# A change to a kernel

A Trainium2 kernel in Tile for eight cores. Each change is traced through the code before it is run; then its result is given, and at the end why.

## The inputs

From the reference program:

~~~python
kernel_name = 'mk_recurrent_d2_jaxref_r8_8caf19'
~~~

The reference program's inputs, by name, type and shape, before any split over the cores:

~~~text
L0_attn_x: bfloat16 [16, 256, 128]
L0_attn_W_w: bfloat16 [384, 128]
L0_attn_W_b: bfloat16 [384]
L0_attn_proj_w: bfloat16 [128, 128]
L0_attn_proj_b: bfloat16 [128]
L0_attn_ln_g: bfloat16 [128]
L0_attn_ln_b: bfloat16 [128]
L0_attn_rpb: bfloat16 [511, 16]
L0_ffn_gate_W: bfloat16 [128, 8]
L0_ffn_gate_b: bfloat16 [8]
L0_ffn_W1: bfloat16 [8, 128, 512]
L0_ffn_b1: bfloat16 [8, 512]
L0_ffn_W2: bfloat16 [8, 512, 128]
L0_ffn_b2: bfloat16 [8, 128]
L1_attn_W_Q: bfloat16 [128, 128]
L1_attn_W_K: bfloat16 [128, 128]
L1_attn_W_V: bfloat16 [128, 128]
L1_ffn_Wr: bfloat16 [128, 8]
L1_ffn_rb: bfloat16 [8]
L1_ffn_W1: bfloat16 [8, 128, 256]
L1_ffn_W2: bfloat16 [8, 256, 128]
L1_ffn_W3: bfloat16 [8, 128, 256]
L1_ffn_Ws1: bfloat16 [128, 256]
L1_ffn_Ws2: bfloat16 [256, 128]
L1_ffn_Ws3: bfloat16 [128, 256]
~~~

## The kernel

This version passes the check below. Parts that the changes do not touch are left out, as marked.

~~~python
import numpy as np
import ml_dtypes
from contextlib import ExitStack
import concourse.bass as bass
import concourse.tile as tile
from concourse import mybir
F32 = mybir.dt.float32
F16 = mybir.dt.float16
BF = mybir.dt.bfloat16
AF = mybir.ActivationFunctionType
ALU = mybir.AluOpType
AX = mybir.AxisListType
PERM = np.arange(256).reshape(128, 2).T.reshape(256)
def input_shard_spec():
    return {"L0_attn_x": (("core_a", "core_b", "hbm"), None, None)}
def _constants():
    p = np.arange(128)
    ident = np.eye(128, dtype=np.float32)
    flip = np.eye(128, dtype=np.float32)[::-1].copy()
    upper = (p[:, None] <= p[None, :]).astype(np.float32)
    cb1 = np.concatenate([ident, flip, upper], axis=1).astype(ml_dtypes.bfloat16)
    n = PERM.astype(np.float64)
    decay = 0.9 ** np.abs(n[:, None] - n[None, :])
    decay = decay.reshape(2, 128, 256).transpose(1, 0, 2).reshape(128, 512).astype(ml_dtypes.bfloat16)
    d = 128
    scale_vec = (np.arange(0, d, 2, dtype=np.float64) + 0.4 * d) / (1.4 * d)
    power = np.arange(256, dtype=np.float64) / 512.0
    scale = scale_vec[None, :] ** power[:, None]
    inv_freq = 1.0 / 10000.0 ** (np.arange(64, dtype=np.float64) / 64)
    sinus = np.arange(256, dtype=np.float64)[:, None] * inv_freq[None, :]
    rep = lambda a: np.repeat(a, 2, axis=-1).T[:, PERM]
    tabs = [np.cos(sinus) * scale, np.sin(sinus) * scale, np.cos(sinus) / scale, np.sin(sinus) / scale]
    tabs = np.concatenate([rep(a) for a in tabs], axis=1).astype(np.float16)
    iota = (np.arange(1024) + 1.0).astype(np.float16).reshape(1, 1024)
    masks = np.stack([((p % 32) // 8 == m) for m in range(4)], axis=1)
    prior = np.broadcast_to(np.arange(8, 0, -1), (128, 8))
    eoff = np.broadcast_to(128 * np.arange(8), (128, 8))
    scol = p[:, None] + 1 + 128 * np.arange(8)[None, :]
    cf = np.concatenate([masks, prior, eoff, scol], axis=1).astype(np.float32)
    blk = (np.arange(1024)[None, :] // 128 == np.arange(8)[:, None]).astype(ml_dtypes.bfloat16)
    return cb1, decay, tabs, iota, cf, blk
def kernel(tc, ins, outs):
    nc = tc.nc
    out = outs[0]
    ins = {k: v[tuple(slice(None) for _ in v.shape)] for k, v in ins.items()}
    consts = [nc.inline_tensor(a, name=n) for a, n in zip(_constants(), ("c_b", "c_decay", "c_tabs", "c_iota", "c_f", "c_blk"))]
    cb_d, decay_d, tabs_d, iota_d, cf_d, blk_d = consts
    with ExitStack() as st:
        st.enter_context(nc.allow_non_contiguous_dma(reason="small parameter loads"))
        st.enter_context(nc.allow_low_precision(reason="bf16 activations"))
        wp = st.enter_context(tc.tile_pool(name="weights", bufs=1))
        sp = st.enter_context(tc.tile_pool(name="work", bufs=2))
        dp = st.enter_context(tc.tile_pool(name="dram", bufs=1, space=bass.MemoryType.DRAM))
        pbig = st.enter_context(tc.tile_pool(name="pbig", bufs=2, space=bass.MemoryType.PSUM))
        pps = st.enter_context(tc.tile_pool(name="pps", bufs=4, space=bass.MemoryType.PSUM))
        def big():
            return pbig.tile([128, 1024], F32, name="big", tag="big")
        def ps(dt=F32):
            return pps.tile([128, 512 if dt == F32 else 1024], dt, name="ps", tag="ps")
        V, S, G, T = nc.vector, nc.scalar, nc.gpsimd, nc.tensor
# ... lines 61 to 64 left out
        xs = [wp.tile([128, 2, 128], BF, name=f"xs{b}") for b in range(2)]
        cb = wp.tile([128, 384], BF, name="cb")
        ident, flip, upper = cb[:, 0:128], cb[:, 128:256], cb[:, 256:384]
        ww = wp.tile([128, 3, 128], BF, name="ww")
        rp = wp.tile([128, 2, 16], BF, name="rp")
        cf = wp.tile([128, 28], F32, name="cf")
        hm, prior, eoff, scol = cf[:, 0:4], cf[:, 4:12], cf[:, 12:20], cf[:, 20:28]
        wb3 = wp.tile([128, 3], BF, name="wb3")
        gw = wp.tile([128, 8], BF, name="gw")
        iot = wp.tile([128, 1024], F16, name="iot")
        pw = wp.tile([128, 128], BF, name="pw")
        rowp = wp.tile([128, 128], BF, name="rowp")
        blk = wp.tile([128, 1024], BF, name="blk")
        b1 = wp.tile([128, 512], BF, name="b1")
        w1 = wp.tile([128, 8, 512], BF, name="w1")
        w2 = wp.tile([128, 8, 4, 128], BF, name="w2")
        b2 = wp.tile([128, 1024], BF, name="b2")
        wq = wp.tile([128, 128], BF, name="wq")
        wk = wp.tile([128, 128], BF, name="wk")
        wv = wp.tile([128, 128], BF, name="wv")
        wr = wp.tile([128, 8], BF, name="wr")
        tabs = wp.tile([128, 1024], F16, name="tabs")
        dec = wp.tile([128, 512], BF, name="dec")
        m1 = wp.tile([128, 9, 256], BF, name="m1")
        m3 = wp.tile([128, 9, 256], BF, name="m3")
        m2 = wp.tile([128, 9, 2, 128], BF, name="m2")
        EB = wp.tile([128, 16, 256], BF, name="EB")
        erd = dp.tile([16, 384], BF, name="erd")
        ER = wp.tile([16, 384], BF, name="ER")
        qtab, ktab = tabs[:, 0:512], tabs[:, 512:1024]
        decay = dec[:].rearrange("p (a k) -> p a k", a=2)
        EBv = EB[:].rearrange("p (jj a mm b) q -> p jj a mm b q", jj=2, a=2, mm=2)
        def bcast_load(q, name, src, n):
            t = wp.tile([128, n], BF, name=name)
            q(out=t[:], in_=src.rearrange("(o d) -> o d", o=1).broadcast_to([128, n]))
            return t
        MS = tc.manual_schedule
        ET = mybir.EngineType
        with MS(engines={ET.SP}):
            ld(out=xs[0][:], in_=x_d[0].rearrange("(p i) d -> p i d", i=2))
            ld(out=xs[1][:], in_=x_d[1].rearrange("(p i) d -> p i d", i=2))
# ... lines 106 to 112 left out
        with MS(engines={ET.SP}):
# ... lines 114 to 116 left out
        ones = wp.tile([128, 128], BF, name="ones")
        V.memset(ones[:], 1.0)
        fl = wp.tile([128, 69], BF, name="fl")
        nhalf = wp.tile([128, 4], F32, name="nhalf")
        G.memset(nhalf[:], -0.5)
        def stats(srcs, tag):
            n = len(srcs)
            st6 = sp.tile([128, n, 6], F32, name="st6", tag=tag + "6")
            mv = sp.tile([128, n, 2], F32, name="mv", tag=tag + "mv")
            rs = sp.tile([128, n], F32, name="rs", tag=tag + "rs")
            for i in range(n):
                V.bn_stats(out=st6[:, i, :], in_=srcs[i])
            for i in range(n):
                V.bn_aggr(out=mv[:, i, :], in_=st6[:, i, :])
            ve = sp.tile([128, n], F32, name="ve", tag=tag + "ve")
            V.tensor_scalar_add(out=ve[:], in0=mv[:, :, 1], scalar1=1e-5)
            G.tensor_tensor(out=rs[:], in0=ve[:], in1=nhalf[:, 0:n], op=ALU.pow)
            return mv, rs
        def normalise(dsts, srcs, mv, rs):
            for i, (dst, src) in enumerate(zip(dsts, srcs)):
                V.tensor_scalar(out=dst, in0=src, scalar1=mv[:, i, 0:1], scalar2=rs[:, i : i + 1], op0=ALU.subtract, op1=ALU.mult)
        two = lambda t: [t[:, i, :] for i in range(2)]
        def evac(eng, dst, src):
            if eng == "v":
                V.tensor_copy(out=dst, in_=src)
            else:
                S.copy(out=dst, in_=src)
        def trans(dst, srcs, eng="v", perm=None):
            p = ps(BF)
            n = len(srcs)
            for i, s in enumerate(srcs):
                T.transpose(p[:, i * 128 : (i + 1) * 128], s, ident if perm is None else perm)
            evac(eng, dst, p[:, 0 : n * 128])
        def trans_nat(dst, srcs, eng, perm=None):
            p = ps(BF)
            for i, s in enumerate(srcs):
                T.transpose(p[:, i * 128 : (i + 1) * 128], s, ident if perm is None else perm)
            evac(eng, dst.rearrange("d (p i) -> d i p", i=2), p[:, 0:256].rearrange("d (i p) -> d i p", i=2))
        bc3 = lambda t, n: t.rearrange("p (o e) -> p o e", o=1).broadcast_to([128, n, 8])
        bl3 = lambda t, n: t.rearrange("p (i o) -> p i o", o=1).broadcast_to([128, n, 8])
        def first_max(lv, n, dst, tag):
            mx = sp.tile([128, n], F32, name="mx", tag=tag + "mx")
            V.reduce_max(out=mx[:], in_=lv, axis=AX.X)
            eq = sp.tile([128, n, 8], F32, name="eq", tag=tag + "eq")
            V.tensor_tensor(out=eq[:], in0=lv, in1=bl3(mx[:], n), op=ALU.is_equal)
            V.tensor_mul(out=eq[:], in0=eq[:], in1=bc3(prior, n))
            pm = sp.tile([128, n], F32, name="pm", tag=tag + "pm")
            V.reduce_max(out=pm[:], in_=eq[:], axis=AX.X)
            V.tensor_tensor(out=dst, in0=eq[:], in1=bl3(pm[:], n), op=ALU.is_equal)
        start_order = MS(engines={ET.DVE, ET.Activation, ET.Pool, ET.PE})
        start_order.__enter__()
        isq = float(1.0 / np.sqrt(128.0))
        G.memset(ER[:, 0:128], 0.0)
        G.memset(fl[:, 68:69], 1.0)
        vs = [wp.tile([128, 2, 16, 9], BF, name=f"vs{b}") for b in range(2)]
        xT = [wp.tile([128, 256], BF, name=f"xT{b}") for b in range(2)]
        xn = [wp.tile([128, 2, 128], BF, name=f"xn{b}") for b in range(2)]
        xnT = [wp.tile([128, 256], BF, name=f"xnT{b}") for b in range(2)]
        xnR = [wp.tile([128, 256], BF, name=f"xnR{b}") for b in range(2)]
        qT = [wp.tile([128, 256], BF, name=f"qT{b}") for b in range(2)]
        km = [[wp.tile([128, 256], BF, name=f"km{m}_{b}") for m in range(4)] for b in range(2)]
        h0 = wp.tile([128, 4, 1024], BF, name="h0")
        scr = wp.tile([128, 1], F32, name="scr")
        S.activation(out=scr[:], in_=ones[:, 0:1], func=AF.Exp)
# ... lines 181 to 193 left out
        gc = wp.tile([128, 8], F32, name="gc")
        V.scalar_tensor_tensor(out=gc[:], in0=gps[:, 0:8], scalar=-1.0 / 128, in1=gw[:], op0=ALU.mult, op1=ALU.add)
        wbf = wp.tile([128, 3], F32, name="wbf")
        V.tensor_copy(out=wbf[:], in_=wb3[:])
        gh = wp.tile([128, 2, 8], BF, name="gh")
        V.tensor_copy(out=gh[:, 0, :], in_=gc[:])
        normalise(two(xn[0]), two(xs[0]), mv0[0], rs0[0])
        V.tensor_sub(out=gh[:, 1, :], in0=gc[:], in1=gh[:, 0, :])
        normalise(two(xn[1]), two(xs[1]), mv0[1], rs0[1])
        kbm = wp.tile([128, 4], F32, name="kbm")
        V.tensor_scalar_mul(out=kbm[:], in0=hm, scalar1=wbf[:, 1:2])
        wT = wp.tile([128, 384], BF, name="wT")
# ... lines 206 to 210 left out
        for i in range(4):
            for k in range(2):
                T.matmul(lps[:, i * 8 : i * 8 + 8], lhsT=xT[i // 2][:, (i % 2) * 128 : (i % 2) * 128 + 128], rhs=gh[:, k, :], start=(k == 0), stop=(k == 1))
        def keys_queries(b, engines):
            p = ps()
            T.matmul(p[:, 0:256], lhsT=wT[:, 0:128], rhs=xnT[b][:], start=True, stop=True)
            T.matmul(p[:, 256:512], lhsT=wT[:, 128:256], rhs=xnR[b][:], start=True, stop=True)
            ops = [lambda e: (S.activation(out=qT[b][:], in_=p[:, 0:256], func=AF.Identity, bias=wbf[:, 0:1]) if e == "s" else V.tensor_scalar_add(out=qT[b][:], in0=p[:, 0:256], scalar1=wbf[:, 0:1]))]
            for m in range(4):
                def op(e, m=m):
                    if e == "s":
                        S.activation(out=km[b][m][:], in_=p[:, 256:512], func=AF.Identity, bias=kbm[:, m : m + 1], scale=hm[:, m : m + 1])
                    else:
                        V.tensor_scalar(out=km[b][m][:], in0=p[:, 256:512], scalar1=wbf[:, 1:2], scalar2=hm[:, m : m + 1], op0=ALU.add, op1=ALU.mult)
                ops.append(op)
            for e, op in zip(engines, ops):
                op(e)
        def values(b, eng):
            p = ps()
            for i in range(2):
                T.matmul(p[:, i * 128 : (i + 1) * 128], lhsT=xnR[b][:, i * 128 : (i + 1) * 128], rhs=wT[:, 256:384], start=True, stop=True)
            evac(eng, vs[b][:, :, :, 0:8], p[:, 0:256].rearrange("p (i h d) -> p i h d", i=2, h=16))
        keys_queries(0, "sssss")
        lg = wp.tile([128, 4, 8], F32, name="lg")
        for i in range(4):
            V.scalar_tensor_tensor(out=lg[:, i, :], in0=lps[:, i * 8 : i * 8 + 8], scalar=rs0[i // 2][:, i % 2 : i % 2 + 1], in1=gb[:], op0=ALU.mult, op1=ALU.add)
        mk = wp.tile([128, 4, 8], BF, name="mk")
# ... lines 238 to 241 left out
        rmx = wp.tile([16, 2], F32, name="rmx")
        V.reduce_max(out=rmx[:, 0:1], in_=rps[0:16, 0:256], axis=AX.X)
        pe2 = wp.tile([128, 2, 4, 8], F32, name="pe2")
        V.tensor_mul(out=pe2[:, 1], in0=mk[:], in1=bc3(eoff, 4))
        ch = wp.tile([16, 1], F32, name="ch")
        V.tensor_scalar(out=ch[:], in0=rmx[:, 0:1], scalar1=rps[0:16, 0:1], scalar2=-0.5, op0=ALU.add, op1=ALU.mult)
# ... lines 248 to 251 left out
        S.activation(out=ER[:, 128:384], in_=rps[0:16, 0:256], func=AF.Exp, bias=ch[:], scale=1.0)
        def scores0(b, t):
# ... lines 254 to 272 left out
            e = sp.tile([128, 1024], BF, name="e", tag="e", bufs=12)
# ... lines 274 to 276 left out
            EBT[b].append((ev, eb))
        def mask0(b, t):
            ev, eb = EBT[b][t]
            (G if t in POOL_T[b] else V).tensor_mul(out=ev, in0=ev, in1=eb)
        POOL_T = ((0, 1), (0, 2))
        EBT = [[], []]
# ... lines 283 to 285 left out
        V.tensor_mul(out=pe2[:, 0], in0=cps[:, 0:32].rearrange("p (i e) -> p i e", i=4), in1=mk[:])
        po = wp.tile([128, 2, 4], F32, name="po")
        V.reduce_sum(out=po[:], in_=pe2[:], axis=AX.X)
        slot = wp.tile([128, 4], F32, name="slot")
        V.tensor_add(out=slot[:], in0=po[:, 0, :], in1=po[:, 1, :])
# ... lines 291 to 293 left out
        for i in range(4):
            t = wp.tile([128, 1024], BF, name=f"Pd{i}")
            V.tensor_scalar(out=t[:], in0=iot[:], scalar1=slot[:, i : i + 1], scalar2=None, op0=ALU.is_equal)
            Pd.append(t)
        V.tensor_reduce(out=rmx[:, 1:2], in_=rps[0:16, 0:256], axis=AX.X, op=ALU.min)
        with MS(engines={ET.SP}):
# ... lines 300 to 330 left out
        xe = [wp.tile([128, 512], BF, name=f"xe{hf}") for hf in range(2)]
# ... lines 332 to 338 left out
        pob = wp.tile([128, 2, 4], BF, name="pob")
        V.tensor_copy(out=pob[:], in_=po[:])
        V.tensor_scalar(out=fl[:, 64:68], in0=po[:, 0, :], scalar1=128.5, scalar2=None, op0=ALU.is_lt)
        w1v = w1[:].rearrange("p e (q c) -> p e c q", c=4)
        def experts_in(hf, c2):
            hs = slice(hf * 512, hf * 512 + 512)
            hp = big()
# ... lines 346 to 360 left out
        projT = wp.tile([128, 128], BF, name="projT")
        trans(projT[:], [pw[:]], "v")
        lng2 = wp.tile([128, 128], BF, name="lng2")
        lnb2 = wp.tile([128, 128], BF, name="lnb2")
        G.tensor_scalar_mul(out=lng2[:], in0=lng[:], scalar1=0.5)
        G.tensor_scalar_mul(out=lnb2[:], in0=lnb[:], scalar1=0.5)
        brow = wp.tile([128, 128], BF, name="brow")
        bps = ps()
        T.matmul(bps[:, 0:128], lhsT=wb3[:, 2:3].broadcast_to([128, 128]), rhs=projT[:], start=True, stop=True)
        V.tensor_add(out=brow[:], in0=bps[:, 0:128], in1=rowp[:])
        bc = lambda t: t[:].rearrange("p (o d) -> p o d", o=1).broadcast_to([128, 2, 128])
        def project0(xn_, on, gates, dst):
            ga, gx = gates
            y = ps()
            oT = sp.tile([128, 256], BF, name="oT", tag="oT")
            trans(oT[:], [on[:, i, :] for i in range(2)], "v")
            for i in range(2):
                sl = slice(i * 128, i * 128 + 128)
                T.matmul(y[:, sl], lhsT=ident, rhs=xn_[:, i, :], start=True, stop=False)
                T.matmul(y[:, sl], lhsT=ident, rhs=brow[:], start=False, stop=False)
                T.matmul(y[:, sl], lhsT=oT[:].rearrange("d (p i) -> d i p", i=2)[:, i, :], rhs=projT[:], start=False, stop=True)
            yv = y[:, 0:256].rearrange("p (i d) -> p i d", i=2)
            mv, rs = stats(two(yv), "sy")
            yc = sp.tile([128, 2, 128], F32, name="yc", tag="yc")
            for i in range(2):
                V.scalar_tensor_tensor(out=yc[:, i, :], in0=yv[:, i, :], scalar=mv[:, i, 0:1], in1=ga[:, i, :], op0=ALU.subtract, op1=ALU.mult)
            for i in range(2):
                V.scalar_tensor_tensor(out=dst[:, i, :], in0=yc[:, i, :], scalar=rs[:, i : i + 1], in1=gx[:, i, :], op0=ALU.mult, op1=ALU.add)
        def attention0(b):
            o_ps = pps.tile([128, 2, 16, 9], F32, name="o_ps", tag="ps")
            for h in range(16):
                j, m = h // 4, h % 4
                e0 = E0[b][(j // 2) * 2 + m // 2]
                o0 = (j % 2) * 512 + (m % 2) * 256
                e1 = E0[b][4 + j // 2]
                o1 = (j % 2) * 512 + m * 128
                T.matmul(o_ps[:, 0, h, :], lhsT=e0[:, o0 : o0 + 128], rhs=vs[b][:, 1, h, :], start=True, stop=True)
                T.matmul(o_ps[:, 1, h, :], lhsT=e0[:, o0 + 128 : o0 + 256], rhs=vs[b][:, 1, h, :], start=True, stop=False)
                T.matmul(o_ps[:, 1, h, :], lhsT=e1[:, o1 : o1 + 128], rhs=vs[b][:, 0, h, :], start=False, stop=True)
            rc = sp.tile([128, 2, 16], F32, name="rc", tag="rc")
            V.reciprocal(out=rc[:], in_=o_ps[:, :, :, 8])
            on = sp.tile([128, 2, 128], BF, name="on", tag="on")
            for i in range(2):
                V.tensor_mul(out=on[:, i, :].rearrange("p (h d) -> p h d", h=16), in0=o_ps[:, i, :, 0:8], in1=rc[:, i, :].rearrange("p (h o) -> p h o", o=1).broadcast_to([128, 16, 8]))
            cl = sp.tile([128, 2, 16], F32, name="cl", tag="cl")
            V.tensor_scalar(out=cl[:], in0=o_ps[:, :, :, 8], scalar1=1e-17, scalar2=1e35, op0=ALU.max, op1=ALU.min)
            V.tensor_tensor(out=fl[:, 32 * b : 32 * b + 32].rearrange("p (i h) -> p i h", i=2), in0=cl[:], in1=o_ps[:, :, :, 8], op=ALU.is_equal)
            return on
        def gate(fo_ap, xs_):
            th = sp.tile([128, 256], BF, name="th", tag="th")
            S.activation(out=th[:], in_=fo_ap, func=AF.Tanh, scale=0.5)
            g2 = sp.tile([128, 2, 128], BF, name="g2", tag="g2")
            V.scalar_tensor_tensor(out=g2[:].rearrange("p i d -> p (i d)"), in0=th[:], scalar=1.0, in1=fo_ap, op0=ALU.add, op1=ALU.mult)
            ga = sp.tile([128, 2, 128], BF, name="ga", tag="ga")
            V.tensor_mul(out=ga[:], in0=g2[:], in1=bc(lng2))
            V.tensor_mul(out=g2[:], in0=g2[:], in1=bc(lnb2))
            gx = sp.tile([128, 2, 128], F32, name="gx", tag="gx")
            V.tensor_add(out=gx[:], in0=g2[:], in1=xs_)
            return ga, gx
        x1 = [wp.tile([128, 2, 128], F32, name=f"x1_{b}") for b in range(2)]
        PT = wp.tile([128, 8, 512], BF, name="PT")
        ye = [wp.tile([128, 512], BF, name=f"ye{hf}") for hf in range(2)]
        slb = ps()
        for i in range(4):
            for k in range(2):
                T.matmul(slb[:, i * 128 : i * 128 + 128], lhsT=pob[:, k, i : i + 1].broadcast_to([128, 128]), rhs=ident, start=(k == 0), stop=(k == 1))
        sl16 = wp.tile([128, 512], F16, name="sl16")
        evac("v", sl16[:], slb[:])
        for e in range(8):
            V.tensor_scalar(out=PT[:, e, :], in0=sl16[:], scalar1=scol[:, e : e + 1], scalar2=None, op0=ALU.is_equal)
        def experts_mid(hf):
            yp = ps()
            for e4 in range(4):
                e = hf * 4 + e4
                for c in range(4):
                    T.matmul(yp[:, e4 * 128 : e4 * 128 + 128], lhsT=h0[:, c, e * 128 : e * 128 + 128], rhs=w2[:, e, c, :], start=(c == 0), stop=(c == 3))
            V.tensor_add(out=ye[hf][:], in0=yp[:], in1=b2[:, hf * 512 : hf * 512 + 512])
        def experts_out(b, fo):
            for i in range(2 * b, 2 * b + 2):
                for e in range(8):
                    T.matmul(fo[:, i * 128 : i * 128 + 128], lhsT=PT[:, e, i * 128 : i * 128 + 128], rhs=ye[e // 4][:, (e % 4) * 128 : (e % 4) * 128 + 128], start=(e == 0), stop=(e == 7))
            return gate(fo[:, b * 256 : b * 256 + 256], xs[b][:])
        experts_mid(0)
        for t in range(2):
# ... lines 445 to 452 left out
        gates = [experts_out(b, fo) for b in range(2)]
        project0(xn[0], on0[0], gates[0], x1[0])
        on0.append(attention0(1))
        project0(xn[1], on0[1], gates[1], x1[1])
        rg = wp.tile([16, 2], F32, name="rg")
        V.tensor_scalar_add(out=rg[:], in0=rmx[:], scalar1=ch[:])
        rg2 = wp.tile([16, 2], F32, name="rg2")
        V.tensor_scalar(out=rg2[:], in0=rg[:], scalar1=-80.0, scalar2=30.0, op0=ALU.max, op1=ALU.min)
        V.tensor_tensor(out=rg2[:], in0=rg2[:], in1=rg[:], op=ALU.is_equal)
        V.tensor_mul(out=fl[0:16, 68:69], in0=rg2[:, 0:1], in1=rg2[:, 1:2])
        fps = ps()
        T.matmul(fps[0:1, 0:69], lhsT=ones[:, 0:1], rhs=fl[:], start=True, stop=True)
        fsum = wp.tile([1, 1], F32, name="fsum")
        V.reduce_sum(out=fsum[:], in_=fps[0:1, 0:69], axis=AX.X)
        flag = wp.tile([1, 1], mybir.dt.int32, name="flag")
        V.tensor_scalar(out=flag[:], in0=fsum[:], scalar1=8831.5, scalar2=None, op0=ALU.is_lt)
        fv = nc.values_load(flag[0:1, 0:1], min_val=0, max_val=1)
        def scaled(w_ap, tokens, dst, eng):
            dg = sp.tile([128, 8, 128], BF, name="dg", tag="dg")
            G.affine_select(
                out=dg[:], in_=w_ap.rearrange("p (e o) -> p e o", o=1).broadcast_to([128, 8, 128]),
                compare_op=ALU.is_equal, fill=0.0, base=0, pattern=[[0, 8], [-1, 128]], channel_multiplier=1,
            )
            for hf in range(2):
                p = ps()
                T.matmul(p[:], lhsT=tokens, rhs=dg[:, hf * 4 : hf * 4 + 4, :], start=True, stop=True)
                evac("v" if hf == eng else "s", dst[:, hf * 4 : hf * 4 + 4, :], p[:].rearrange("p (e t) -> p e t", e=4))
        def fallback():
            un = lambda shape, dt, name: sp.tile(shape, dt, name=name, tag=name, bufs=1)
            xsu, xnu, mku = un([128, 512], BF, "xsu"), un([128, 512], BF, "xnu"), un([128, 32], BF, "mku")
            xnTu, xnRu, x1u = un([128, 512], BF, "xnTu"), un([128, 512], BF, "xnRu"), un([128, 512], F32, "x1u")
            for b in range(2):
                sl = slice(b * 256, b * 256 + 256)
                G.tensor_copy(out=xsu[:, sl], in_=xs[b][:].rearrange("p i d -> p (i d)"))
                G.tensor_copy(out=xnu[:, sl], in_=xn[b][:].rearrange("p i d -> p (i d)"))
                G.tensor_copy(out=xnTu[:, sl], in_=xnT[b][:])
                G.tensor_copy(out=xnRu[:, sl], in_=xnR[b][:])
            G.tensor_copy(out=mku[:], in_=mk[:].rearrange("p i e -> p (i e)"))
            with tc.For_i(0, 2) as bi:
# ... lines 492 to 509 left out
                for blkq in range(2):
# ... lines 511 to 513 left out
                    for j in range(4):
# ... lines 515 to 535 left out
                        for m in range(4):
                            for k in range(2):
                                T.matmul(op[:, m * 8 : m * 8 + 8], lhsT=pT[:, 2 * m + k, :], rhs=vn[:, k, (4 * j + m) * 8 : (4 * j + m) * 8 + 8], start=(k == 0), stop=(k == 1))
                        V.tensor_copy(out=on[:, 1 - blkq, 32 * j : 32 * j + 32], in_=op[:, 0:32])
                xm = sp.tile([128, 8, 256], BF, name="xm", tag="lo", bufs=1)
                mT = un([8, 256], BF, "mT")
                p = ps(BF)
                for i in range(2):
                    T.transpose(p[0:8, i * 128 : (i + 1) * 128], mkc[:, i * 8 : i * 8 + 8], ident)
                    scaled(mkc[:, i * 8 : i * 8 + 8], xnc[:, i * 128 : i * 128 + 128], xm[:, :, i * 128 : i * 128 + 128], i)
                V.tensor_copy(out=mT[:], in_=p[0:8, 0:256])
                h = un([128, 4, 256], BF, "hd")
                for c in range(4):
# ... lines 549 to 551 left out
                    T.matmul(hp[:, 0:256], lhsT=b1[0:8, :].rearrange("e (q c) -> e c q", c=4)[:, c, :], rhs=mT[:], start=False, stop=True)
                    S.activation(out=h[:, c, :], in_=hp[:, 0:256], func=AF.Gelu)
                fo = ps()
                for i in range(2):
                    pr = un([128, 8, 128], BF, "pr")
                    for hf in range(2):
# ... lines 558 to 561 left out
                        V.tensor_add(out=t[:], in0=yp[:], in1=b2[:, hf * 512 : hf * 512 + 512])
                        V.tensor_mul(out=pr[:, hf * 4 : hf * 4 + 4, :], in0=t[:].rearrange("p (e d) -> p e d", e=4), in1=mkc[:, i * 8 + hf * 4 : i * 8 + hf * 4 + 4].rearrange("p (e o) -> p e o", o=1).broadcast_to([128, 4, 128]))
                    for e in range(8):
                        T.matmul(fo[:, i * 128 : i * 128 + 128], lhsT=ident, rhs=pr[:, e, :], start=(e == 0), stop=(e == 7))
                gates = gate(fo[:, 0:256], xsc[:].rearrange("p (i d) -> p i d", i=2))
                x1c = un([128, 2, 128], F32, "x1c")
                project0(xnc[:].rearrange("p (i d) -> p i d", i=2), on, gates, x1c)
                V.tensor_copy(out=x1u[:, bass.ds(bi * 256, 256)], in_=x1c[:].rearrange("p i d -> p (i d)"))
            for b in range(2):
                V.tensor_copy(out=x1[b][:].rearrange("p i d -> p (i d)"), in_=x1u[:, b * 256 : b * 256 + 256])
        with tc.If(fv > 0):
            fallback()
        wrot = wp.tile([128, 2, 128], BF, name="wrot")
        for i, w in enumerate((wq, wk)):
            src = w[:].rearrange("p (h two) -> p h two", two=2)
            dst = wrot[:, i, :].rearrange("p (h two) -> p h two", two=2)
            G.tensor_scalar_mul(out=dst[:, :, 0], in0=src[:, :, 1], scalar1=-1.0)
            G.tensor_copy(out=dst[:, :, 1], in_=src[:, :, 0])
        m1v = m1[:].rearrange("p e (q c) -> p e c q", c=2)
        m3v = m3[:].rearrange("p e (q c) -> p e c q", c=2)
        def qkv1(nT):
            qk = []
            for i, (w, tab) in enumerate(((wq, qtab), (wk, ktab))):
                p = ps()
                T.matmul(p[:, 0:256], lhsT=w[:], rhs=nT[:], start=True, stop=True)
                T.matmul(p[:, 256:512], lhsT=wrot[:, i, :], rhs=nT[:], start=True, stop=True)
                t = sp.tile([128, 512], BF, name="qkt", tag="qkt")
                V.tensor_mul(out=t[:], in0=p[:], in1=tab)
                r = sp.tile([128, 256], BF, name="qk", tag=f"qk{i}")
                V.tensor_add(out=r[:], in0=t[:, 0:256], in1=t[:, 256:512])
                qk.append(r)
            q, k = qk
            s_ps = ps()
            for i in range(2):
                T.matmul(s_ps[:, i * 256 : i * 256 + 256], lhsT=q[:, i * 128 : i * 128 + 128], rhs=k[:], start=True, stop=True)
            mx = sp.tile([128, 2], F32, name="mx1", tag="mx1")
            V.reduce_max(out=mx[:], in_=s_ps[:].rearrange("p (i k) -> p i k", i=2), axis=AX.X, negate=True)
            pe = sp.tile([128, 2, 256], BF, name="pe", tag="pe")
            sm = sp.tile([128, 2], F32, name="sm", tag="sm")
            for i in range(2):
                S.activation(out=pe[:, i, :], in_=s_ps[:, i * 256 : i * 256 + 256], func=AF.Exp, bias=mx[:, i : i + 1], scale=1.0, accum_out=sm[:, i : i + 1])
            return pe, sm
        def values1(nT):
            vp = ps()
            for i in range(2):
                T.matmul(vp[:, i * 128 : i * 128 + 128], lhsT=nT[:, i * 128 : i * 128 + 128], rhs=wv[:], start=True, stop=True)
            v = sp.tile([128, 2, 128], BF, name="v", tag="v")
            S.copy(out=v[:].rearrange("p i d -> p (i d)"), in_=vp[:, 0:256])
            return v
        def mix1(pe, sm, v):
            rc = sp.tile([128, 2], F32, name="rc1", tag="rc1")
            V.reciprocal(out=rc[:], in_=sm[:])
            V.tensor_mul(out=pe[:], in0=pe[:], in1=decay)
            pT = sp.tile([128, 2, 256], BF, name="pT", tag="pT")
            trans(pT[:].rearrange("p a q -> p (a q)"), [pe[:, i, k * 128 : k * 128 + 128] for k in range(2) for i in range(2)], "v")
            op = ps()
            for i in range(2):
                for k2 in range(2):
                    T.matmul(op[:, i * 128 : i * 128 + 128], lhsT=pT[:, k2, i * 128 : i * 128 + 128], rhs=v[:, k2, :], start=(k2 == 0), stop=(k2 == 1))
            s1 = sp.tile([128, 2, 128], BF, name="s1", tag="s1t")
            for i in range(2):
                V.tensor_scalar_mul(out=s1[:, i, :], in0=op[:, i * 128 : i * 128 + 128], scalar1=rc[:, i : i + 1])
            return s1
        def gate_part(nT, g0_, ng):
            vb = big()
            for e in range(g0_, g0_ + ng):
                for c in range(2):
                    o = (e - g0_) * 512 + c * 256
                    T.matmul(vb[:, o : o + 256], lhsT=m3v[:, e, c, :], rhs=nT[:], start=True, stop=True)
            sl = sp.tile([128, 1024], BF, name="sl", tag="sl", bufs=3)
            S.activation(out=sl[:, 0 : ng * 512], in_=vb[:, 0 : ng * 512], func=AF.Silu)
            return sl
        def ffn1(b, nT, xw):
            acc = ps()
            for g0_, ng in ((8, 1), (0, 2), (2, 2), (4, 2), (6, 2)):
                sl = gate_part(nT, g0_, ng)
                for e in range(g0_, g0_ + ng):
                    ub = ps()
                    for c in range(2):
                        T.matmul(ub[:, c * 256 : c * 256 + 256], lhsT=m1v[:, e, c, :], rhs=(xw[:, e, :] if e < 8 else nT[:]), start=True, stop=True)
                    hh = sp.tile([128, 2, 256], BF, name="hh", tag="hh", bufs=3)
                    o = (e - g0_) * 512
                    V.tensor_mul(out=hh[:].rearrange("p c t -> p (c t)"), in0=ub[:], in1=sl[:, o : o + 512])
                    for i in range(2):
                        for c in range(2):
                            T.matmul(acc[:, i * 128 : i * 128 + 128], lhsT=hh[:, c, i * 128 : i * 128 + 128], rhs=m2[:, e, c, :], start=(e == 8 and c == 0 and i == 0), stop=(e == 7 and c == 1), skip_group_check=True)
            gg = sp.tile([128, 2, 128], BF, name="gg", tag="gg")
            S.activation(out=gg[:].rearrange("p i d -> p (i d)"), in_=acc[:, 0:256], func=AF.Silu)
            return gg
        mine = [wp.tile([128, 256], BF, name=f"mine{b}") for b in range(2)]
        every = [wp.tile([128, 8, 256], BF, name=f"every{b}") for b in range(2)]
        with tc.collective(replica_groups=[list(range(8))], shared_outs=[every[0][:], every[1][:]], sems=2) as cc:
            x1t = two(x1[0]) + two(x1[1])
            mv, rs = stats(x1t, "s1")
            n1 = [wp.tile([128, 2, 128], BF, name=f"n1_{b}") for b in range(2)]
            normalise(two(n1[0]) + two(n1[1]), x1t, mv, rs)
            nT = [wp.tile([128, 256], BF, name=f"nT{b}") for b in range(2)]
            for b in range(2):
                trans(nT[b][:], two(n1[b]), "s")
            pes = [qkv1(nT[b]) for b in range(2)]
            lp = ps()
            for i in range(4):
                T.matmul(lp[:, i * 8 : i * 8 + 8], lhsT=nT[i // 2][:, (i % 2) * 128 : (i % 2) * 128 + 128], rhs=wr[:], start=True, stop=True)
            wide = lambda name, dt=F32: wp.tile([128, 4, 8], dt, name=name)
            l, lr, ma, mb, df, dm, wg = wide("l"), wide("lr"), wide("ma"), wide("mb"), wide("df"), wide("dm"), wide("wg", BF)
            V.tensor_scalar_mul(out=l[:], in0=lp[:, 0:32].rearrange("p (i e) -> p i e", i=4), scalar1=isq)
            V.tensor_add(out=lr[:], in0=l[:], in1=bc3(rb[:], 4))
            first_max(lr[:], 4, ma[:], "t1")
            V.scalar_tensor_tensor(out=lr[:], in0=ma[:], scalar=-1e30, in1=lr[:], op0=ALU.mult, op1=ALU.add)
            first_max(lr[:], 4, mb[:], "t2")
            V.tensor_sub(out=df[:], in0=ma[:], in1=mb[:])
            V.tensor_mul(out=dm[:], in0=df[:], in1=l[:])
            dl = wp.tile([128, 4], F32, name="dl")
            V.reduce_sum(out=dl[:], in_=dm[:], axis=AX.X)
            th1 = wp.tile([128, 4], F32, name="th1")
            S.activation(out=th1[:], in_=dl[:], func=AF.Tanh, scale=0.5)
            V.tensor_add(out=ma[:], in0=ma[:], in1=mb[:])
            V.tensor_mul(out=df[:], in0=df[:], in1=bl3(th1[:], 4))
            V.tensor_add(out=df[:], in0=df[:], in1=ma[:])
            V.tensor_scalar_mul(out=wg[:], in0=df[:], scalar1=0.5)
            xw = []
            for b in range(2):
                t = wp.tile([128, 8, 256], BF, name=f"xw{b}")
                for i in range(2):
                    scaled(wg[:, 2 * b + i, :], n1[b][:, i, :], t[:, :, i * 128 : i * 128 + 128], i)
                xw.append(t)
            s1 = []
            for b in range(2):
                s1.append(mix1(*pes[b], values1(nT[b])))
            for b in range(2):
                gg = ffn1(b, nT[b], xw[b])
                V.tensor_mul(out=s1[b][:], in0=s1[b][:], in1=gg[:])
                V.tensor_add(out=mine[b][:].rearrange("p (i d) -> p i d", i=2), in0=s1[b][:], in1=x1[b][:])
                cc.remote_dma_broadcast_einops(every[b][:], mine[b][:], remote_sem=cc.sems[b], repeat="R p f -> S p R f")
            ov = out.rearrange("(r b) (p i) d -> b p r (i d)", b=2, i=2)
            for b in range(2):
                cc.wait_inc(cc.sems[b], 16, acquire=[every[b][:]])
                for g in range(2):
                    (nc.sync if g else nc.scalar).dma_start(out=ov[b][:, 4 * g : 4 * g + 4, :], in_=every[b][:, 4 * g : 4 * g + 4, :])
~~~

## The check

Each version is built for the chip and then run in the instruction-level simulator with its race detector on. The run must end, and the outputs must be finite and agree with the reference within bounds. A version can fail by a data race, a semaphore race, a deadlock, NaN or inf, wrong values, a read of memory that it has not written, or a refusal by the build. The simulator fills memory that was never written with NaN and refuses most reads of bytes that still belong to an earlier tile. Tile gives a tile its slot at its first write; tiles of one tag take their slots in the order in which the code first writes them, while other ready work may be reordered; a deadlock over slots is found when the kernel is built.

## Change 1, to the kernel above

~~~diff
--- before.py
+++ after.py
@@ -36,7 +36,8 @@
     prior = np.broadcast_to(np.arange(8, 0, -1), (128, 8))
     eoff = np.broadcast_to(128 * np.arange(8), (128, 8))
     scol = p[:, None] + 1 + 128 * np.arange(8)[None, :]
-    cf = np.concatenate([masks, prior, eoff, scol], axis=1).astype(np.float32)
+    ecol = np.broadcast_to(np.arange(8), (128, 8))
+    cf = np.concatenate([masks, prior, eoff, scol, ecol], axis=1).astype(np.float32)
     blk = (np.arange(1024)[None, :] // 128 == np.arange(8)[:, None]).astype(ml_dtypes.bfloat16)
     return cb1, decay, tabs, iota, cf, blk
 def kernel(tc, ins, outs):
@@ -67,7 +68,7 @@
         ident, flip, upper = cb[:, 0:128], cb[:, 128:256], cb[:, 256:384]
         ww = wp.tile([128, 3, 128], BF, name="ww")
         rp = wp.tile([128, 2, 16], BF, name="rp")
-        cf = wp.tile([128, 28], F32, name="cf")
+        cf = wp.tile([128, 36], F32, name="cf")
         hm, prior, eoff, scol = cf[:, 0:4], cf[:, 4:12], cf[:, 12:20], cf[:, 20:28]
         wb3 = wp.tile([128, 3], BF, name="wb3")
         gw = wp.tile([128, 8], BF, name="gw")
@@ -453,6 +454,131 @@
         gates = [experts_out(b, fo) for b in range(2)]
         project0(xn[0], on0[0], gates[0], x1[0])
         on0.append(attention0(1))
+        wrot = wp.tile([128, 2, 128], BF, name="wrot")
+        for i, w in enumerate((wq, wk)):
+            src = w[:].rearrange("p (h two) -> p h two", two=2)
+            dst = wrot[:, i, :].rearrange("p (h two) -> p h two", two=2)
+            G.tensor_scalar_mul(out=dst[:, :, 0], in0=src[:, :, 1], scalar1=-1.0)
+            G.tensor_copy(out=dst[:, :, 1], in_=src[:, :, 0])
+        m1v = m1[:].rearrange("p e (q c) -> p e c q", c=2)
+        m3v = m3[:].rearrange("p e (q c) -> p e c q", c=2)
+        n1 = [wp.tile([128, 2, 128], BF, name=f"n1_{b}") for b in range(2)]
+        nT = [wp.tile([128, 256], BF, name=f"nT{b}") for b in range(2)]
+        wg = [wp.tile([128, 2, 8], BF, name=f"wg{b}") for b in range(2)]
+        s1 = [wp.tile([128, 2, 128], BF, name=f"s1_{b}") for b in range(2)]
+        xw = [wp.tile([128, 8, 256], BF, name=f"xw{b}") for b in range(2)]
+        ecol = cf[:, 28:36]
+        def norm1(b):
+            x1t = two(x1[b])
+            mv, rs = stats(x1t, "s1")
+            yield
+            normalise(two(n1[b]), x1t, mv, rs)
+            trans(nT[b][:], two(n1[b]), "s")
+            yield
+        def route1(b):
+            lp = ps()
+            for i in range(2):
+                T.matmul(lp[:, i * 8 : i * 8 + 8], lhsT=nT[b][:, i * 128 : i * 128 + 128], rhs=wr[:], start=True, stop=True)
+            wide = lambda n, dt=F32: sp.tile([128, 2, 8], dt, name=n, tag=n)
+            l, lr, m8, ma, df, th = wide("l"), wide("lr"), wide("m8"), wide("ma"), wide("df"), wide("thr")
+            i8 = wide("i8", mybir.dt.uint16)
+            lv = lp[:, 0:16].rearrange("p (i e) -> p i e", i=2)
+            V.scalar_tensor_tensor(out=lr[:], in0=lv, scalar=isq, in1=bc3(rb[:], 2), op0=ALU.mult, op1=ALU.add)
+            V.tensor_scalar_mul(out=l[:], in0=lv, scalar1=isq)
+            yield
+            for i in range(2):
+                V.max(out=m8[:, i, :], in_=lr[:, i, :])
+            for i in range(2):
+                V.max_index(out=i8[:, i, :], in_max=m8[:, i, :], in_values=lr[:, i, :])
+            yield
+            e2 = sp.tile([128, 2, 2, 8], F32, name="e2", tag="e2")
+            V.tensor_tensor(
+                out=e2[:], in0=ecol.rearrange("p (a k e) -> p a k e", a=1, k=1).broadcast_to([128, 2, 2, 8]),
+                in1=i8[:, :, 0:2].rearrange("p i (k o) -> p i k o", o=1).broadcast_to([128, 2, 2, 8]), op=ALU.is_equal,
+            )
+            yield
+            V.tensor_add(out=ma[:], in0=e2[:, :, 0, :], in1=e2[:, :, 1, :])
+            yield
+            V.tensor_mul(out=df[:], in0=ma[:], in1=l[:])
+            yield
+            dl = sp.tile([128, 2], F32, name="dl", tag="dl")
+            V.reduce_sum(out=dl[:], in_=df[:], axis=AX.X)
+            yield
+            V.scalar_tensor_tensor(out=df[:], in0=bl3(dl[:], 2), scalar=-0.5, in1=l[:], op0=ALU.mult, op1=ALU.add)
+            S.activation(out=th[:], in_=df[:], func=AF.Tanh)
+            V.tensor_scalar_mul(out=ma[:], in0=ma[:], scalar1=0.5)
+            yield
+            V.scalar_tensor_tensor(out=wg[b][:], in0=th[:], scalar=1.0, in1=ma[:], op0=ALU.add, op1=ALU.mult)
+            yield
+        def weigh1(b):
+            for i in range(2):
+                t = sp.tile([128, 8, 128], BF, name="dg", tag="dg")
+                (G if i else V).tensor_mul(
+                    out=t[:], in0=n1[b][:, i, :].rearrange("p (o d) -> p o d", o=1).broadcast_to([128, 8, 128]),
+                    in1=wg[b][:, i, :].rearrange("p (e o) -> p e o", o=1).broadcast_to([128, 8, 128]),
+                )
+                p = ps(BF)
+                for e in range(8):
+                    T.transpose(p[:, e * 128 : e * 128 + 128], t[:, e, :], ident)
+                S.copy(out=xw[b][:, :, i * 128 : i * 128 + 128], in_=p[:].rearrange("p (e t) -> p e t", e=8))
+                yield
+        def mix1(b):
+            qk = []
+            for i, (w, tab) in enumerate(((wq, qtab), (wk, ktab))):
+                p = ps()
+                T.matmul(p[:, 0:256], lhsT=w[:], rhs=nT[b][:], start=True, stop=True)
+                T.matmul(p[:, 256:512], lhsT=wrot[:, i, :], rhs=nT[b][:], start=True, stop=True)
+                t = sp.tile([128, 512], BF, name="qkt", tag="qkt")
+                V.tensor_mul(out=t[:], in0=p[:], in1=tab)
+                r = sp.tile([128, 256], BF, name="qk", tag=f"qk{i}")
+                qk.append(r)
+                yield
+                V.tensor_add(out=r[:], in0=t[:, 0:256], in1=t[:, 256:512])
+                yield
+            q, k = qk
+            s_ps = ps()
+            for i in range(2):
+                T.matmul(s_ps[:, i * 256 : i * 256 + 256], lhsT=q[:, i * 128 : i * 128 + 128], rhs=k[:], start=True, stop=True)
+            yield
+            mx = sp.tile([128, 2], F32, name="mx1", tag="mx1")
+            V.reduce_max(out=mx[:], in_=s_ps[:].rearrange("p (i k) -> p i k", i=2), axis=AX.X, negate=True)
+            yield
+            pe = sp.tile([128, 2, 256], BF, name="pe", tag="pe")
+            sm = sp.tile([128, 2], F32, name="sm", tag="sm")
+            for i in range(2):
+                S.activation(out=pe[:, i, :], in_=s_ps[:, i * 256 : i * 256 + 256], func=AF.Exp, bias=mx[:, i : i + 1], scale=1.0, accum_out=sm[:, i : i + 1])
+            vp = ps()
+            for i in range(2):
+                T.matmul(vp[:, i * 128 : i * 128 + 128], lhsT=nT[b][:, i * 128 : i * 128 + 128], rhs=wv[:], start=True, stop=True)
+            v = sp.tile([128, 2, 128], BF, name="v", tag="v")
+            S.copy(out=v[:].rearrange("p i d -> p (i d)"), in_=vp[:, 0:256])
+            G.tensor_mul(out=pe[:], in0=pe[:], in1=decay)
+            yield
+            rc = sp.tile([128, 2], F32, name="rc1", tag="rc1")
+            V.reciprocal(out=rc[:], in_=sm[:])
+            pT = sp.tile([128, 2, 256], BF, name="pT", tag="pT")
+            trans(pT[:].rearrange("p a q -> p (a q)"), [pe[:, i, k * 128 : k * 128 + 128] for k in range(2) for i in range(2)], "v")
+            yield
+            op = ps()
+            for i in range(2):
+                for k2 in range(2):
+                    T.matmul(op[:, i * 128 : i * 128 + 128], lhsT=pT[:, k2, i * 128 : i * 128 + 128], rhs=v[:, k2, :], start=(k2 == 0), stop=(k2 == 1))
+            for i in range(2):
+                S.activation(out=s1[b][:, i, :], in_=op[:, i * 128 : i * 128 + 128], func=AF.Copy, scale=rc[:, i : i + 1])
+            yield
+        def run(*gens):
+            gens = list(gens)
+            while gens:
+                for g in list(gens):
+                    if next(g, g) is g:
+                        gens.remove(g)
+        def chain(*gens):
+            for g in gens:
+                yield from g
+        def first1(b):
+            run(norm1(b))
+            run(chain(route1(b), weigh1(b)), mix1(b))
+        first1(0)
         project0(xn[1], on0[1], gates[1], x1[1])
         rg = wp.tile([16, 2], F32, name="rg")
         V.tensor_scalar_add(out=rg[:], in0=rmx[:], scalar1=ch[:])
@@ -569,130 +695,63 @@
                 V.tensor_copy(out=x1u[:, bass.ds(bi * 256, 256)], in_=x1c[:].rearrange("p i d -> p (i d)"))
             for b in range(2):
                 V.tensor_copy(out=x1[b][:].rearrange("p i d -> p (i d)"), in_=x1u[:, b * 256 : b * 256 + 256])
+            first1(0)
         with tc.If(fv > 0):
             fallback()
-        wrot = wp.tile([128, 2, 128], BF, name="wrot")
-        for i, w in enumerate((wq, wk)):
-            src = w[:].rearrange("p (h two) -> p h two", two=2)
-            dst = wrot[:, i, :].rearrange("p (h two) -> p h two", two=2)
-            G.tensor_scalar_mul(out=dst[:, :, 0], in0=src[:, :, 1], scalar1=-1.0)
-            G.tensor_copy(out=dst[:, :, 1], in_=src[:, :, 0])
-        m1v = m1[:].rearrange("p e (q c) -> p e c q", c=2)
-        m3v = m3[:].rearrange("p e (q c) -> p e c q", c=2)
-        def qkv1(nT):
-            qk = []
-            for i, (w, tab) in enumerate(((wq, qtab), (wk, ktab))):
-                p = ps()
-                T.matmul(p[:, 0:256], lhsT=w[:], rhs=nT[:], start=True, stop=True)
-                T.matmul(p[:, 256:512], lhsT=wrot[:, i, :], rhs=nT[:], start=True, stop=True)
-                t = sp.tile([128, 512], BF, name="qkt", tag="qkt")
-                V.tensor_mul(out=t[:], in0=p[:], in1=tab)
-                r = sp.tile([128, 256], BF, name="qk", tag=f"qk{i}")
-                V.tensor_add(out=r[:], in0=t[:, 0:256], in1=t[:, 256:512])
-                qk.append(r)
-            q, k = qk
-            s_ps = ps()
-            for i in range(2):
-                T.matmul(s_ps[:, i * 256 : i * 256 + 256], lhsT=q[:, i * 128 : i * 128 + 128], rhs=k[:], start=True, stop=True)
-            mx = sp.tile([128, 2], F32, name="mx1", tag="mx1")
-            V.reduce_max(out=mx[:], in_=s_ps[:].rearrange("p (i k) -> p i k", i=2), axis=AX.X, negate=True)
-            pe = sp.tile([128, 2, 256], BF, name="pe", tag="pe")
-            sm = sp.tile([128, 2], F32, name="sm", tag="sm")
-            for i in range(2):
-                S.activation(out=pe[:, i, :], in_=s_ps[:, i * 256 : i * 256 + 256], func=AF.Exp, bias=mx[:, i : i + 1], scale=1.0, accum_out=sm[:, i : i + 1])
-            return pe, sm
-        def values1(nT):
-            vp = ps()
-            for i in range(2):
-                T.matmul(vp[:, i * 128 : i * 128 + 128], lhsT=nT[:, i * 128 : i * 128 + 128], rhs=wv[:], start=True, stop=True)
-            v = sp.tile([128, 2, 128], BF, name="v", tag="v")
-            S.copy(out=v[:].rearrange("p i d -> p (i d)"), in_=vp[:, 0:256])
-            return v
-        def mix1(pe, sm, v):
-            rc = sp.tile([128, 2], F32, name="rc1", tag="rc1")
-            V.reciprocal(out=rc[:], in_=sm[:])
-            V.tensor_mul(out=pe[:], in0=pe[:], in1=decay)
-            pT = sp.tile([128, 2, 256], BF, name="pT", tag="pT")
-            trans(pT[:].rearrange("p a q -> p (a q)"), [pe[:, i, k * 128 : k * 128 + 128] for k in range(2) for i in range(2)], "v")
-            op = ps()
-            for i in range(2):
-                for k2 in range(2):
-                    T.matmul(op[:, i * 128 : i * 128 + 128], lhsT=pT[:, k2, i * 128 : i * 128 + 128], rhs=v[:, k2, :], start=(k2 == 0), stop=(k2 == 1))
-            s1 = sp.tile([128, 2, 128], BF, name="s1", tag="s1t")
-            for i in range(2):
-                V.tensor_scalar_mul(out=s1[:, i, :], in0=op[:, i * 128 : i * 128 + 128], scalar1=rc[:, i : i + 1])
-            return s1
-        def gate_part(nT, g0_, ng):
-            vb = big()
-            for e in range(g0_, g0_ + ng):
+        def ffn1(b):
+            acc = ps()
+            sls = {}
+            def gate_part(g0_, ng):
+                vb = big()
+                for e in range(g0_, g0_ + ng):
+                    for c in range(2):
+                        o = (e - g0_) * 512 + c * 256
+                        T.matmul(vb[:, o : o + 256], lhsT=m3v[:, e, c, :], rhs=nT[b][:], start=True, stop=True)
+                sl = sp.tile([128, 1024], BF, name="e", tag="e", bufs=12)
+                S.activation(out=sl[:, 0 : ng * 512], in_=vb[:, 0 : ng * 512], func=AF.Silu)
+                for e in range(g0_, g0_ + ng):
+                    sls[e] = sl[:, (e - g0_) * 512 : (e - g0_) * 512 + 512]
+            def up_part(e):
+                ub = ps()
                 for c in range(2):
-                    o = (e - g0_) * 512 + c * 256
-                    T.matmul(vb[:, o : o + 256], lhsT=m3v[:, e, c, :], rhs=nT[:], start=True, stop=True)
-            sl = sp.tile([128, 1024], BF, name="sl", tag="sl", bufs=3)
-            S.activation(out=sl[:, 0 : ng * 512], in_=vb[:, 0 : ng * 512], func=AF.Silu)
-            return sl
-        def ffn1(b, nT, xw):
-            acc = ps()
-            for g0_, ng in ((8, 1), (0, 2), (2, 2), (4, 2), (6, 2)):
-                sl = gate_part(nT, g0_, ng)
-                for e in range(g0_, g0_ + ng):
-                    ub = ps()
+                    T.matmul(ub[:, c * 256 : c * 256 + 256], lhsT=m1v[:, e, c, :], rhs=(xw[b][:, e, :] if e < 8 else nT[b][:]), start=True, stop=True)
+                hh = sp.tile([128, 2, 256], BF, name="hh", tag="hh", bufs=3)
+                V.tensor_mul(out=hh[:].rearrange("p c t -> p (c t)"), in0=ub[:], in1=sls[e])
+                return hh
+            def down_part(e, hh):
+                for i in range(2):
                     for c in range(2):
-                        T.matmul(ub[:, c * 256 : c * 256 + 256], lhsT=m1v[:, e, c, :], rhs=(xw[:, e, :] if e < 8 else nT[:]), start=True, stop=True)
-                    hh = sp.tile([128, 2, 256], BF, name="hh", tag="hh", bufs=3)
-                    o = (e - g0_) * 512
-                    V.tensor_mul(out=hh[:].rearrange("p c t -> p (c t)"), in0=ub[:], in1=sl[:, o : o + 512])
-                    for i in range(2):
-                        for c in range(2):
-                            T.matmul(acc[:, i * 128 : i * 128 + 128], lhsT=hh[:, c, i * 128 : i * 128 + 128], rhs=m2[:, e, c, :], start=(e == 8 and c == 0 and i == 0), stop=(e == 7 and c == 1), skip_group_check=True)
+                        T.matmul(acc[:, i * 128 : i * 128 + 128], lhsT=hh[:, c, i * 128 : i * 128 + 128], rhs=m2[:, e, c, :], start=(e == 8 and c == 0 and i == 0), stop=(e == 7 and c == 1), skip_group_check=True)
+            prev = None
+            gate_part(8, 1)
+            gate_part(0, 2)
+            yield
+            for e in (8, 0, 1, 2, 3, 4, 5, 6, 7):
+                hh = up_part(e)
+                if e in (0, 2, 4):
+                    gate_part(e + 2, 2)
+                if prev is not None:
+                    down_part(*prev)
+                prev = (e, hh)
+                yield
+            down_part(*prev)
             gg = sp.tile([128, 2, 128], BF, name="gg", tag="gg")
             S.activation(out=gg[:].rearrange("p i d -> p (i d)"), in_=acc[:, 0:256], func=AF.Silu)
-            return gg
+            yield
+            V.tensor_mul(out=s1[b][:], in0=s1[b][:], in1=gg[:])
+            V.tensor_add(out=mine[b][:].rearrange("p (i d) -> p i d", i=2), in0=s1[b][:], in1=x1[b][:])
+            cc.remote_dma_broadcast_einops(every[b][:], mine[b][:], remote_sem=cc.sems[b], repeat="R p f -> S p R f")
+            yield
         mine = [wp.tile([128, 256], BF, name=f"mine{b}") for b in range(2)]
         every = [wp.tile([128, 8, 256], BF, name=f"every{b}") for b in range(2)]
         with tc.collective(replica_groups=[list(range(8))], shared_outs=[every[0][:], every[1][:]], sems=2) as cc:
-            x1t = two(x1[0]) + two(x1[1])
-            mv, rs = stats(x1t, "s1")
-            n1 = [wp.tile([128, 2, 128], BF, name=f"n1_{b}") for b in range(2)]
-            normalise(two(n1[0]) + two(n1[1]), x1t, mv, rs)
-            nT = [wp.tile([128, 256], BF, name=f"nT{b}") for b in range(2)]
-            for b in range(2):
-                trans(nT[b][:], two(n1[b]), "s")
-            pes = [qkv1(nT[b]) for b in range(2)]
-            lp = ps()
-            for i in range(4):
-                T.matmul(lp[:, i * 8 : i * 8 + 8], lhsT=nT[i // 2][:, (i % 2) * 128 : (i % 2) * 128 + 128], rhs=wr[:], start=True, stop=True)
-            wide = lambda name, dt=F32: wp.tile([128, 4, 8], dt, name=name)
-            l, lr, ma, mb, df, dm, wg = wide("l"), wide("lr"), wide("ma"), wide("mb"), wide("df"), wide("dm"), wide("wg", BF)
-            V.tensor_scalar_mul(out=l[:], in0=lp[:, 0:32].rearrange("p (i e) -> p i e", i=4), scalar1=isq)
-            V.tensor_add(out=lr[:], in0=l[:], in1=bc3(rb[:], 4))
-            first_max(lr[:], 4, ma[:], "t1")
-            V.scalar_tensor_tensor(out=lr[:], in0=ma[:], scalar=-1e30, in1=lr[:], op0=ALU.mult, op1=ALU.add)
-            first_max(lr[:], 4, mb[:], "t2")
-            V.tensor_sub(out=df[:], in0=ma[:], in1=mb[:])
-            V.tensor_mul(out=dm[:], in0=df[:], in1=l[:])
-            dl = wp.tile([128, 4], F32, name="dl")
-            V.reduce_sum(out=dl[:], in_=dm[:], axis=AX.X)
-            th1 = wp.tile([128, 4], F32, name="th1")
-            S.activation(out=th1[:], in_=dl[:], func=AF.Tanh, scale=0.5)
-            V.tensor_add(out=ma[:], in0=ma[:], in1=mb[:])
-            V.tensor_mul(out=df[:], in0=df[:], in1=bl3(th1[:], 4))
-            V.tensor_add(out=df[:], in0=df[:], in1=ma[:])
-            V.tensor_scalar_mul(out=wg[:], in0=df[:], scalar1=0.5)
-            xw = []
-            for b in range(2):
-                t = wp.tile([128, 8, 256], BF, name=f"xw{b}")
-                for i in range(2):
-                    scaled(wg[:, 2 * b + i, :], n1[b][:, i, :], t[:, :, i * 128 : i * 128 + 128], i)
-                xw.append(t)
-            s1 = []
-            for b in range(2):
-                s1.append(mix1(*pes[b], values1(nT[b])))
-            for b in range(2):
-                gg = ffn1(b, nT[b], xw[b])
-                V.tensor_mul(out=s1[b][:], in0=s1[b][:], in1=gg[:])
-                V.tensor_add(out=mine[b][:].rearrange("p (i d) -> p i d", i=2), in0=s1[b][:], in1=x1[b][:])
-                cc.remote_dma_broadcast_einops(every[b][:], mine[b][:], remote_sem=cc.sems[b], repeat="R p f -> S p R f")
+            with MS(engines={ET.DVE, ET.Activation, ET.Pool, ET.PE}):
+                f0, f1 = ffn1(0), ffn1(1)
+                run(norm1(1))
+                next(f0)
+                next(f0)
+                run(chain(route1(1), weigh1(1)), mix1(1), f0)
+                run(f1)
             ov = out.rearrange("(r b) (p i) d -> b p r (i d)", b=2, i=2)
             for b in range(2):
                 cc.wait_inc(cc.sems[b], 16, acquire=[every[b][:]])
~~~

### Trace

1. Hunks in order.
- `_constants`: `ecol` (0..7 on every partition) appended, so the `cf` array is 4+8+8+8+8 = 36 columns and the SBUF tile `cf` is [128, 36].
- After `attention0(1)`: `wrot`, `m1v`, `m3v` move up. `wp` tiles `n1`, `nT`, `wg`, `s1`, `xw`, two each. New generators `norm1`, `route1`, `weigh1`, `mix1`, drivers `run` and `chain`, then `first1(0)`. Tags: `ps`, `dg`, `qkt`, `qk0/1`, `pe`, `sm`, `v`, `pT`, and small ones.
- `fallback` ends with `first1(0)`.
- Old `qkv1`, `values1`, `mix1`, `gate_part` and `ffn1` removed. The new `ffn1` generator uses `big`, `ps`, `hh`, `gg`, and tag `e` instead of `sl`.
- Collective body: a manual order on DVE, Activation, Pool and PE that interleaves batch 1's work with `f0`, then `run(f1)`. Semaphores `cc.sems[0..1]` and the waits stay.

2. Who writes `cf[:, 28:36]`? The array and the tile agree at 36 columns. The load of `cf` is in left-out lines that the diff does not touch. Nothing printed narrows it to 28.

3. Are the inputs of the moved block written before it? `wq`, `wk`, `wv`, `wr`, `tabs`, `dec` and `m1..m3` have their loads in left-out lines, and all of those before the old `wrot` position that could hold them (up to line 452, or inside `fallback`) need a look. The visible code between insertion and old position has no load, and a load inside a conditional would not serve the passing version. So the loads precede the insertion. `x1[0]` is written by `project0(xn[0], ...)` two lines earlier. `n1[0]` and `nT[0]` come from `norm1(0)`, run to its end before `route1` and `mix1` start.

4. Routing arithmetic, by hand. `lr = isq*lp + rb`, with one PSUM operand and one SBUF operand; the Trainium skill's page on PSUM permits at most one PSUM tensor input. `l = isq*lp`. `V.max` takes 8 values per token and gives 8 sorted; `max_index` gives their positions in uint16. `e2[p,i,k,e] = (e == i8[p,i,k])` for k = 0, 1. Input 1 has steps (8, 1, 0) over three free dims and input 0 is a broadcast. The skill's page on scalar operands gives that layout three 3-D patterns, so it fits, and small integers compare exactly in fp32.

5. Is the weight the same function? `ma` marks the two winners, and `dl = l1 + l2`. Next `df = l_e - 0.5*(l1+l2)`, which for the winner is 0.5*(l1-l2). Then `(tanh(df)+1)*0.5*ma` gives sigmoid(l1-l2) and its complement, and 0 elsewhere. The old code gave 0.5*(ma+mb + (ma-mb)*tanh(0.5*(l1-l2))), which is identical. `ma` is halved only after `df = ma*l` was formed, and `df` is rewritten only after `reduce_sum` read it; the tracked dependencies keep that.

6. `weigh1`: `t[p,e,d] = n1[p,i,d]*wg[p,i,e]`. Transposing block e gives [d, token], which goes to `xw[b][:, e, i*128:...]`. The old `scaled` produced tokens-transposed times diag(w), which is the same array. The PSUM tile holds 8*128 bf16 = 2048 bytes, one bank. Each transpose is unit-step and of even length, so elements land where addressed. Pool touches only SBUF here (`t`, `n1`, `wg`; and `pe`, `decay` in `mix1`). Activation reads PSUM and writes SBUF.

7. `mix1`: `accum_out` sums the raw exponentials before `G.tensor_mul` applies decay, as before. `r` is appended to `qk` before it is written, but `q, k = qk` is used only after both adds. Scaling moved to Activation with `func=AF.Copy, scale=rc[...]`; the skill's ScalarE page allows a [128,1] pointer scale, and the default bias adds nothing. Legal.

8. Could slots of `ps` (4) run out in the interleaved order? `run(norm1(1))` leaves none live. The first `next(f0)` does two gate parts in `big`, each emptied by its Silu. The second does `up_part(8)`, whose `ub` is emptied at once.
- Round 1: `lp` written and read by both V ops; `p` written and multiplied; `ub` for e=0; then `acc` gets its first write in `down_part(8)`. Live afterwards: `acc`.
- Round 5: `s_ps` written and left live; `f0` does e=4. At the peak `acc`, `s_ps` and `ub` are 3 of 4.
- Round 6: `mx` reads `s_ps`, e=5; again 3.
- Round 7: Exp ends `s_ps`; `vp` is opened and closed; e=6.
- Round 8: transposes to `pT`; e=7.
- Round 9: `weigh1` i=0, `op`, then `down_part(7)` and `gg`, which ends `acc`.
- Round 10: `weigh1` i=1; `f0` sends.

Never above 4, so program order alone always frees a slot.

9. The other tags. `big` has 2 and at most one live in this order. `hh` has 3: the previous and the current. `dg`, `qkt`, `pe`: one live per batch. Tag `e` has 12: the last printed reads of the exponent tiles are in `attention0(1)`, before any `sl` of `ffn1`; each `ffn1` makes 5. Same shape and dtype [128, 1024] bf16, so the slots do not grow.

10. Accumulation in `acc`. `start` is set only at e=8, c=0, i=0. `down_part` runs 8, 0, 1, ..., 7, so that is the first write of the bank. The i=1 columns find their bits clear and overwrite, then add. Other matmuls with `start` run between, but `acc` is a 2 KiB tile with a bank of its own, and the skill's PSUM page says that clearing stays in one bank.

11. `sls` order: e=8 and 0, 1 are filled first; e=0 issues the gate for 2, 3 before up 2; e=2 for 4, 5; e=4 for 6, 7. Every `sls[e]` exists before use. `up_part(0)` needs `xw[0]`, complete after `first1(0)`.

12. Does the conditional leave stale batch 0 state? If taken, `x1[0]` is rewritten and `first1(0)` then rebuilds `n1[0]`, `nT[0]`, `wg[0]`, `xw[0]`, `s1[0]`. Batch 1's `n1`, `nT`, `wg`, `xw` and `s1` are computed after the conditional. If untaken, the earlier values stand. `fallback` is partly left out; its printed tags do not hold a tile needed afterwards.

13. Sends: `mine[0]` is written, then broadcast with `cc.sems[0]`; `f1` uses `mine[1]` and `cc.sems[1]`. One broadcast per semaphore and the waits of 16 are unchanged. The send in the ordered region depends on earlier instructions only, so no cycle appears. Whether `start_order` is still open at `first1(0)` is in left-out lines; in either case the tiles' dependencies hold.

14. Space: `sl` gives back 6 KiB and the new routing tiles are tens of bytes each, so no shortage.

15. Weighing: no fault found. The riskiest new access is the `ps` slot use with `acc` held across batch 1's generators, closed by the count of 3 in rounds 5 and 6. Residual doubt lies in the mixed uint16/fp32 comparison and the ordered region around the send. A pass is forecast.

Verdict before the run: it passes the check (chance of passing: 80 in 100).

### Result

The version passed the check.

## Why change 1 passed

A near version read memory that it had not written, or went out of bounds:

~~~text
concourse.bass_interp.WorkerFailure: Worker process crashed during simulation: 1 (exit code 1), 2 (exit code 1), 3 (exit code 1), 4 (exit code 1), 5 (exit code 1), 6 (exit code 1), 7 (exit code 1), 8 (exit code 1)
Worker 1 raised RuntimeError: Attempt to read data for sbuf tensor wg1_825 (id: 140) accessed memory that's uninitialized
(The other workers' errors are in this exception's `raised`, and on stderr.)
~~~

From that version to this one:

~~~diff
--- before.py
+++ after.py
@@ -573,8 +573,10 @@
                     if next(g, g) is g:
                         gens.remove(g)
+        def chain(*gens):
+            for g in gens:
+                yield from g
         def first1(b):
             run(norm1(b))
-            run(route1(b), mix1(b))
-            run(weigh1(b))
+            run(chain(route1(b), weigh1(b)), mix1(b))
         first1(0)
         project0(xn[1], on0[1], gates[1], x1[1])
@@ -749,5 +751,5 @@
                 next(f0)
                 next(f0)
-                run(route1(1), mix1(1), f0, weigh1(1))
+                run(chain(route1(1), weigh1(1)), mix1(1), f0)
                 run(f1)
             ov = out.rearrange("(r b) (p i) d -> b p r (i d)", b=2, i=2)
~~~

The place most easily broken is the write of `wg[1]` before `weigh1(1)` reads it, because `run` takes one step from each generator in turn. `route1` reaches `out=wg[b][:]` only in its eighth step. With `run(chain(route1(1), weigh1(1)), mix1(1), f0)`, `yield from` lets `weigh1` begin only when `route1` is exhausted, so its two reads fall in rounds nine and ten.

The near version had `run(route1(1), mix1(1), f0, weigh1(1))`. There `weigh1(1)` takes its first step in round one, and its second in round two, while the write comes in round eight. Both reads of `wg[b][:, i, :]` are thus traced ahead of the only write. Tile's dependencies follow the order in which the code issues accesses, so nothing can make such a read wait. The message names this tile: `wg1_825`, "uninitialized". Batch 0 was safe there, since `run(weigh1(b))` followed the finished `run(route1(b), mix1(b))`.

The other orders hold by count: of the activations, `f0` reads only batch 0's (`nT[0]`, `xw[0]`, `s1[0]`, `x1[0]`), complete after `first1(0)`, and `run(f1)` starts after `xw[1]` is filled. At most three `ps` tiles are live in the traced order, of four. The rule comes from the code and the message together.

On a chip. No chip run of this version is shown, and a pass in the simulator leaves that open.

The trace in hindsight. The forecast was right. Step 8's rounds decide it: recounted, `route1` fills rounds 1 to 8 and `weigh1` rounds 9 and 10. But no step says that `wg[1]` is written in round 8 before those reads, and step 15 ranks `ps` slots as the main risk, so the nearest danger was passed over.

Step 14 is false in "tens of bytes each": `e2` is 2*2*8 fp32, 128 bytes per partition per buffer. The 6 KiB for `sl` is right.

Steps 2, 3, 9, 12 and 13 rest partly on left-out lines. The pass settles, for the simulator, the uint16 comparison and the ordered region around the send.

To carry over. When generators are interleaved step by step in a fixed order, count in which round each shared tile is written and first read. A consumer listed as a separate generator starts in the first round, whatever its place in the list.
